# A change to a kernel

A Trainium2 kernel in Tile. Each change is traced through the code before it is run; then its result is given, and at the end why.

## The inputs

From the reference program:

~~~python
kernel_name = 'mk_conv_preact_d4_conv_nchw512_4be8a2'
~~~

The reference program's inputs, by name, type and shape:

~~~text
x: float32 [1, 512, 64, 64]
L0_conv_wq: float32 [512, 512]
L0_conv_wk: float32 [512, 512]
L0_conv_wv: float32 [512, 512]
L0_conv_wo: float32 [512, 512]
L1_conv_w_in: float32 [1024, 512]
L1_conv_b_in: float32 [1024]
L1_conv_dw_w: float32 [896, 1, 7, 7]
L1_conv_dw_b: float32 [896]
L1_conv_pw0_w: float32 [256, 128]
L1_conv_pw0_b: float32 [256]
L1_conv_pw1_w: float32 [512, 256]
L1_conv_pw1_b: float32 [512]
L1_conv_w_out: float32 [512, 512]
L1_conv_b_out: float32 [512]
L2_conv_w_in: float32 [1024, 512]
L2_conv_b_in: float32 [1024]
L2_conv_dw_w: float32 [896, 1, 7, 7]
L2_conv_dw_b: float32 [896]
L2_conv_pw0_w: float32 [256, 128]
L2_conv_pw0_b: float32 [256]
L2_conv_pw1_w: float32 [512, 256]
L2_conv_pw1_b: float32 [512]
L2_conv_w_out: float32 [512, 512]
L2_conv_b_out: float32 [512]
L3_conv_w_qkv: float32 [768, 512, 1, 1]
L3_conv_s_qkv: float32 [768]
L3_conv_b_qkv: float32 [768]
L3_conv_w_dw: float32 [768, 1, 5, 5]
L3_conv_s_dw: float32 [768]
L3_conv_b_dw: float32 [768]
L3_conv_w_pw: float32 [768]
L3_conv_s_pw: float32 [768]
L3_conv_b_pw: float32 [768]
L3_conv_g_norm: float32 [512]
L3_conv_bt_norm: float32 [512]
L3_conv_w_proj: float32 [512, 512, 1, 1]
L3_conv_s_proj: float32 [512]
L3_conv_b_proj: float32 [512]
~~~

## The kernel

This version passes the check below. Parts that the changes do not touch are left out, as marked.

~~~python
import math
from contextlib import ExitStack
import concourse.bass as bass
import concourse.tile as tile
from concourse import mybir
from concourse.bass import ts
from concourse.masks import make_identity
from concourse._compat import with_exitstack
FP = mybir.dt.float32
AF = mybir.ActivationFunctionType
ALU = mybir.AluOpType
AX = mybir.AxisListType
PSUM = bass.MemoryType.PSUM
P = 128
C = 512
NC = C // P
H = W = 64
N = H * W
BLK = 512
NB = N // BLK
ROWS = BLK // W
HEADS = 8
D = C // HEADS
GROUP = 16
GN_EPS = 1e-5
KS = 7
NDW = 7
KS3 = 5
NQKV = 6
L3_EPS = 1e-5
_VECS = []
for _l in ("L1", "L2"):
    _VECS += [
        (f"{_l}_conv_b_in", 8),
        (f"{_l}_conv_dw_b", 7),
        (f"{_l}_conv_pw0_b", 2),
        (f"{_l}_conv_pw1_b", 4),
        (f"{_l}_conv_b_out", 4),
    ]
for _v in ("s_qkv", "b_qkv"):
    _VECS.append((f"L3_conv_{_v}", 6))
for _v in ("g_norm", "bt_norm", "s_proj", "b_proj"):
    _VECS.append((f"L3_conv_{_v}", 4))
_VEC_AT, _at = {}, 0
for _v, _n in _VECS:
    _VEC_AT[_v] = (_at, _n)
    _at += _n
NVEC = _at
class _Form:
    def __init__(self, phy, phx, jy, by, bx, oy, ox):
        self.phy, self.phx, self.jy, self.by, self.bx, self.oy, self.ox = (
            phy, phx, jy, by, bx, oy, ox,
        )
        self.planes = phy * phx
        self.ch = 32 // self.planes
        self.rows, self.w = H // phy, W // phx
        self.half = self.rows // 2
# ... lines 58 to 60 left out
        self.rounds = BLK // self.n
        self.nr = 16 // self.ch
FORM = _Form(2, 4, 2, 2, 3, (-1, -2), (-1, -1, -1, -1))
FORM3 = _Form(4, 4, 2, 1, 2, (0, 0, -1, -1), (0, 0, -1, -1))
def _group_params(nc, small, psum, stats, gmask):
    mv = small.tile([P, NC, 2], FP, tag="gn_mv", name="gn_mv")
    for c in range(NC):
        nc.vector.bn_aggr(mv[:, c, :], stats[:, c, :, :].rearrange("p b s -> p (b s)"))
    ps = psum.tile([P, BLK], FP, tag="mm", name="gn_ps")
    nc.tensor.matmul(ps[:, 0:NC], gmask, mv[:, :, 0], start=True, stop=True)
    mean = small.tile([P, NC], FP, tag="gn_mean", name="gn_mean")
    nc.vector.tensor_copy(mean, ps[:, 0:NC])
    d = small.tile([P, NC], FP, tag="gn_d", name="gn_d")
    nc.vector.tensor_sub(d, mv[:, :, 0], mean)
    nc.vector.tensor_mul(d, d, d)
    nc.vector.tensor_add(d, d, mv[:, :, 1])
    ps = psum.tile([P, BLK], FP, tag="mm", name="gn_ps")
    nc.tensor.matmul(ps[:, 0:NC], gmask, d, start=True, stop=True)
    a = small.tile([P, NC], FP, tag="gn_a", name="gn_a")
    nc.vector.tensor_scalar(a, ps[:, 0:NC], GN_EPS, None, ALU.add)
    s = small.tile([P, NC], FP, tag="gn_s", name="gn_s")
    nc.scalar.activation(s, a, AF.Sqrt)
    r = small.tile([P, NC], FP, tag="gn_r", name="gn_r")
    nc.vector.reciprocal(r, s)
    t = small.tile([P, NC], FP, tag="gn_t", name="gn_t")
    nc.vector.tensor_mul(t, r, r)
    nc.vector.tensor_mul(t, t, a)
    nc.vector.tensor_scalar(t, t, -0.5, 1.5, ALU.mult, ALU.add)
    nc.vector.tensor_mul(r, r, t)
    return mean, r
@with_exitstack
def trunk_kernel(ctx: ExitStack, tc: tile.TileContext, a: dict, out: bass.AP):
    nc = tc.nc
    base = ctx.enter_context(tc.tile_pool(name="base", bufs=1))
    small = ctx.enter_context(tc.tile_pool(name="small", bufs=1))
    X = base.tile([P, NC, N], FP, tag="X", name="X")
# ... lines 97 to 100 left out
    vec = base.tile([P, NVEC], FP, tag="vec", name="vec")
    nc.gpsimd.dma_start(out=vec, in_=a["vecs"])
    def vcol(name, i):
        at, n = _VEC_AT[name]
        return vec[:, at + i : at + i + 1]
    def vall(name):
        at, n = _VEC_AT[name]
        return vec[:, at : at + n]
    ident = base.tile([P, P], FP, tag="ident", name="ident")
    make_identity(nc, ident)
    gmask = base.tile([P, P], FP, tag="gmask", name="gmask")
    nc.gpsimd.memset(gmask, 1.0 / GROUP)
    for cm, step, first in ((1, -GROUP, 0), (-1, GROUP, GROUP - 1)):
# ... lines 114 to 122 left out
    neg2 = base.tile([D, 1], FP, tag="neg2", name="neg2")
    nc.vector.memset(neg2, -2.0)
    def new_stats():
        return small.tile([P, NC, NB, 6], FP, tag="stats", name="stats")
    dram = ctx.enter_context(tc.tile_pool(name="dram", bufs=1, space=bass.MemoryType.DRAM))
    F = [dram.tile([P, FORM.planes, FORM.plane], FP, tag=f"F{i}", name=f"F{i}") for i in range(NDW)]
    F3 = [
        dram.tile([P, FORM3.planes, FORM3.plane], FP, tag=f"G{i}", name=f"G{i}")
# ... lines 131 to 135 left out
def _attention_general(tc, a, X, O, ident, neg2):
    nc = tc.nc
    scale = D ** -0.5
    gain_in = 1.0 / math.sqrt(C)
    KR = 97
    NT = N // P
    QT = BLK // P
    with tc.tile_pool(name="att1", bufs=1) as p1, tc.tile_pool(
        name="att2", bufs=2
    ) as p2, tc.tile_pool(name="pt", bufs=4) as ptp, tc.tile_pool(
        name="ps_s", bufs=4, space=PSUM
    ) as ps_s, tc.tile_pool(name="ps_av", bufs=2, space=PSUM) as ps_av, tc.tile_pool(
        name="ps_mm", bufs=2, space=PSUM
    ) as ps_mm:
        qa = p1.tile([KR, N], FP, tag="qa", name="qa")
        ka = p1.tile([KR, N], FP, tag="ka", name="ka")
# ... lines 152 to 155 left out
        V = p1.tile([P, NT, 3 * D], FP, tag="V", name="V")
        nc.gpsimd.memset(V[:, :, D : 2 * D], 1.0)
        def project(h):
            w = p1.tile([P, NC, P], FP, tag="wqk", name=f"wqk{h}")
            nc.sync.dma_start(out=w, in_=a["L0_wqk"][h])
            for b in range(NB):
                cols = ts(b, BLK)
                ps = ps_mm.tile([P, BLK], FP, tag="mm", name="ps_qk")
                for c in range(NC):
                    nc.tensor.matmul(
                        ps, w[:, c, :], X[:, c, cols], start=(c == 0), stop=(c == NC - 1)
                    )
                nc.scalar.activation(qa[0:D, cols], ps[0:D, :], AF.Copy, scale=2 * scale * gain_in)
                nc.vector.tensor_scalar(ka[0:D, cols], ps[D:P, :], gain_in, None, ALU.mult)
                sq = p2.tile([D, BLK], FP, tag="sq", name="sq")
                nc.scalar.activation(sq, qa[0:D, cols], AF.Square)
                psa = ps_mm.tile([P, BLK], FP, tag="mm", name="ps_a")
                nc.tensor.matmul(psa[0:1, :], neg2, sq, start=True, stop=True)
                nc.vector.tensor_copy(qa[96:97, cols], psa[0:1, :])
                nc.scalar.copy(ka[64:65, cols], psa[0:1, :])
        def values(pair):
            w = p1.tile([P, NC, P], FP, tag="wv", name=f"wv{pair}")
            nc.sync.dma_start(out=w, in_=a["L0_wv"][pair])
            for g in range(NT // QT):
                ps = ps_mm.tile([P, BLK], FP, tag="mm", name="ps_v")
# ... lines 181 to 195 left out
        def largest(b):
            psm = ps_mm.tile([P, BLK], FP, tag="mm", name="ps_m")
            for i in range(QT):
                t = b * QT + i
                mx = p2.tile([P, NB], FP, tag="mx", name="mx")
                for j in range(NB):
                    ps = ps_s.tile([P, BLK], FP, tag="s", name="ps_s1")
# ... lines 203 to 206 left out
                m = p2.tile([P, 1], FP, tag="m", name="m")
# ... lines 208 to 211 left out
        def attend(h, b):
            pair, odd = divmod(h, 2)
            cols = ts(b, BLK)
            av = ps_av.tile([P, BLK], FP, tag="av", name="av")
            pts = {}
            def score(t):
                ps = ps_s.tile([P, BLK], FP, tag="s", name="ps_s2")
                nc.tensor.matmul(ps, ka[:, ts(t, P)], qa[:, cols], start=True, stop=True)
                pts[t] = ptp.tile([P, BLK], FP, tag="pt", name="pt")
                nc.scalar.activation(pts[t], ps, AF.Exp)
# ... lines 222 to 235 left out
            rd = p2.tile([P, BLK], FP, tag="rd", name="rd")
# ... lines 237 to 260 left out
SUM_LOW, SUM_HIGH = 1e-20, 1e30
def _attention_pairs(tc, a, X, QO, gmask, small, new_stats, okay):
    nc = tc.nc
    scale = D ** -0.5
    gain_in = 1.0 / math.sqrt(C)
    NT = N // P
    QT = BLK // P
    AHEAD = 2
    with tc.tile_pool(name="att1", bufs=1) as p1, tc.tile_pool(
        name="att2", bufs=2
    ) as p2, tc.tile_pool(name="att3", bufs=3) as p3, tc.tile_pool(name="pt", bufs=5) as ptp, tc.tile_pool(
        name="ps_s", bufs=3, space=PSUM
    ) as ps_s, tc.tile_pool(name="ps_av", bufs=1, space=PSUM) as ps_av:
        class _Halves:
            def tile(self, shape, dtype, tag, name):
                return ps_s.tile([P, 2 * BLK], FP, tag="s", name=name)[:, 0:BLK]
        ps_mm = _Halves()
        _normalize(tc, X, gmask, small, ps_mm, new_stats)
        halves = p1.tile([P, 2], FP, tag="halves", name="halves")
# ... lines 280 to 282 left out
        ones = p1.tile([P, D], FP, tag="ones", name="ones")
        nc.vector.memset(ones, 1.0)
        good = p1.tile([P, BLK], FP, tag="good", name="good")
        nc.vector.memset(good, 1.0)
        K = p1.tile([P, N], FP, tag="K", name="K")
        V = p1.tile([P, NT, P], FP, tag="V", name="V")
        A = p1.tile([P, NT, 2], FP, tag="A", name="A")
        def project(pair):
            w = p1.tile([P, 3, NC, P], FP, tag="wqkv", name=f"wqkv{pair}")
            nc.sync.dma_start(out=w, in_=a["L0_wqkv"][pair])
            Q = QO[pair]
            psa = ps_mm.tile([P, BLK], FP, tag="mm", name="ps_a")
            for b in range(NB):
                cols = ts(b, BLK)
                for n in range(2):
                    ps = ps_s.tile([P, 2 * BLK], FP, tag="s", name="ps_qk")[:, 0:BLK]
                    for c in range(NC):
                        nc.tensor.matmul(
                            ps, w[:, n, c, :], X[:, c, cols], start=(c == 0), stop=(c == NC - 1)
                        )
                    if n == 0:
                        nc.scalar.activation(Q[:, cols], ps, AF.Copy, scale=2 * scale * gain_in)
                    else:
                        nc.vector.tensor_scalar(K[:, cols], ps, gain_in, None, ALU.mult)
                sq = p3.tile([P, BLK], FP, tag="row", name="sq")
                nc.scalar.activation(sq, Q[:, cols], AF.Square)
                ps = ps_s.tile([P, 2 * BLK], FP, tag="s", name="ps_v")[:, 0:BLK]
                for i in range(QT):
                    for c in range(NC):
                        nc.tensor.matmul(
                            ps[:, ts(i, P)],
                            X[:, c, ts(b * QT + i, P)],
                            w[:, 2, c, :],
                            start=(c == 0),
                            stop=(c == NC - 1),
                        )
                nc.vector.tensor_scalar(
                    V[:, ts(b, QT), :].rearrange("p t d -> p (t d)"), ps, gain_in, None, ALU.mult
                )
                for i in range(QT):
                    t = b * QT + i
                    nc.tensor.matmul(
                        psa[:, 2 * t : 2 * t + 2], sq[:, ts(i, P)], halves, start=True, stop=True
                    )
            nc.vector.tensor_copy(A.rearrange("p t h -> p (t h)"), psa[:, 0 : 2 * NT])
        def scores(pair, b, t):
            cols = ts(b, BLK)
            ps = ps_s.tile([P, 2 * BLK], FP, tag="s", name="ps_s")
            pt = ptp.tile([P, 2 * BLK], FP, tag="pt", name="pt")
# ... lines 332 to 346 left out
        def values(av, t, pt):
            for half in range(2):
                keys = slice(half * D, (half + 1) * D)
                for h in range(2):
                    rows = slice(h * D, (h + 1) * D)
                    nc.tensor.matmul(
                        av[half][rows, :], V[keys, t, rows], pt[keys, ts(h, BLK)],
                        start=(t == 0), stop=(t == NT - 1),
                    )
        def close(pair, b, av, acc):
            ps = ps_mm.tile([P, BLK], FP, tag="mm", name="ps_d")
# ... lines 358 to 361 left out
            rd = p3.tile([P, BLK], FP, tag="row", name="rd")
# ... lines 363 to 368 left out
        for pair in range(HEADS // 2):
            project(pair)
            done = None
            for b in range(NB):
                av = [
                    ps_av.tile([P, BLK], FP, tag=f"av{i}", name=f"av{i}") for i in range(2)
                ]
                acc = p2.tile([P, 2 * BLK], FP, tag="acc", name="acc")
# ... lines 377 to 392 left out
                avs = p3.tile([P, BLK], FP, tag="row", name="avs")
# ... lines 394 to 397 left out
        one = p1.tile([P, 1], FP, tag="one", name="one")
        nc.vector.tensor_reduce(one, good, AX.X, ALU.min)
        ps = ps_mm.tile([P, BLK], FP, tag="mm", name="ps_ok")
        nc.tensor.matmul(ps[0:1, 0:1], one, ones[:, 0:1], start=True, stop=True)
        nc.vector.tensor_scalar(okay, ps[0:1, 0:1], float(P), None, ALU.is_ge)
def _attention(tc, a, X, vcol, ident, gmask, neg2, small, new_stats):
    nc = tc.nc
    gain_out = 1.0 / math.sqrt(C)
    opool = tc.alloc_tile_pool(name="opool", bufs=1, side="right")
    O = [opool.tile([P, N], FP, tag=f"O{i}", name=f"O{i}") for i in range(NC)]
    okay = small.tile([1, 1], mybir.dt.int32, tag="okay", name="okay")
# ... lines 409 to 413 left out
    with tc.tile_pool(name="wo", bufs=1, side="right") as wop, tc.tile_pool(
        name="xin", bufs=2, side="right"
    ) as xinp, tc.tile_pool(name="ps_o", bufs=4, space=PSUM) as ps_o:
        wo = wop.tile([P, NC, C], FP, tag="wo", name="wo")
        nc.scalar.dma_start(out=wo, in_=a["L0_wo"])
        for b in range(NB):
            cols = ts(b, BLK)
            xin = xinp.tile([P, NC, BLK], FP, tag="xin", name="xin")
            for c in range(NC):
                nc.sync.dma_start(out=xin[:, c, :], in_=a["x"][c, :, cols])
            for o in range(NC):
                ps = ps_o.tile([P, BLK], FP, tag="o", name="ps_o")
# ... lines 426 to 435 left out
class _PlaneConv:
    def __init__(self, ctx, tc, form, F, tmp, psum, nl, bufs):
        nc = self.nc = tc.nc
        self.tc, self.f, self.F, self.tmp, self.psum, self.nl = tc, form, F, tmp, psum, nl
        f = form
        sp = ctx.enter_context(tc.tile_pool(name="pcv", bufs=1))
        self.sp3 = ctx.enter_context(tc.tile_pool(name="pcs", bufs=bufs))
        self.pair = 2 if f.n < 256 else 1
        self.out = {}
        for oy in sorted(set(f.oy)):
            for ox in sorted(set(f.ox)):
                for i in range(4 // len(set(f.oy)) // len(set(f.ox))):
                    t = sp.tile(
# ... lines 449 to 452 left out
        self.turned = sp.tile([P, f.n // 32, f.planes, 32], FP, tag="turned", name="turned")
    def matmul(self, *args, **kw):
        self.tc.keep_in_program_order(self.nc.tensor.matmul(*args, **kw))
    def pixels(self, x, k):
        f = self.f
        py, px = divmod(k * self.pair, f.phx)
        v = x.rearrange("p (r y w x) -> p y x r w", r=f.rows, y=f.phy, x=f.phx)
        return v[:, py, px : px + self.pair, :, :]
    def take(self, i, k, fill):
        f = self.f
        py, px = divmod(k * self.pair, f.phx)
# ... lines 464 to 473 left out
    def load(self, i, hf, wT, r):
        nc, f = self.nc, self.f
        nl = self.nl
        w = self.sp3.tile([P, nl, 4, f.by * f.bx, 32], FP, tag="T", name="T")
        nc.sync.dma_start(
            out=w.rearrange("p r g b m -> p r (g b m)"),
            in_=wT[i, r : r + nl].rearrange("r p x -> p r x"),
        )
        run = (f.half + f.by - 1) * f.fw
        S = self.sp3.tile([P, nl, 4, run], FP, tag="S", name="S")
        F = self.F[i]
        chan = f.planes * f.plane
        for j in range(4):
            rho, jy = divmod(j, f.jy)
            src = bass.AP(
                F.tensor,
                F.offset
                + (rho * f.nr + r) * 4 * f.ch * chan
                + (hf * f.half + jy * f.by) * f.fw,
                [[f.plane, 32], [f.ch * chan, 4 * nl], [1, run]],
            )
            nc.sync.dma_start(out=S[ts(j, 32)].rearrange("p r g n -> p (r g) n"), in_=src)
        return w, S
    def conv(self, i, hf, wT, leave, dst):
        nc, f = self.nc, self.f
        for r0 in range(0, f.nr, f.rounds):
            ps = [self.psum.tile([P, BLK], FP, tag="cv", name="ps_cv") for _ in range(2)]
            for r in range(r0, r0 + f.rounds):
                if r % self.nl == 0:
                    w, S = self.load(i, hf, wT, r)
                for b in range(f.by * f.bx):
                    by, bx = divmod(b, f.bx)
                    for rho in range(2):
                        rows = ts(rho, 64)
                        for g in range(4):
                            self.matmul(
                                ps[rho][ts(g, 32), ts(r - r0, f.n)].rearrange(
                                    "p (r w) -> p r w", w=f.w
                                ),
                                w[rows, r % self.nl, g, b, :],
                                S[rows, r % self.nl, g, :].rearrange(
                                    "p (r w) -> p r w", w=f.fw
                                )[:, by : by + f.half, bx : bx + f.w],
                                start=(b == 0),
                                stop=(b == f.by * f.bx - 1),
                            )
            for rho in range(2):
                self.leave(ps[rho], rho * f.nr + r0, leave)
        nb = f.n // 32
        for q in range(4):
            if f.phy == 4:
                out = dst[q].rearrange("p (r w x) -> p x r w", w=f.w, x=f.phx)
                turned = self.turned[:, :, ts(q, f.phx), :]
            else:
                out = dst[q].rearrange("p (r y w x) -> p y x r w", y=f.phy, w=f.w, x=f.phx)
                turned = self.turned[:, ts(q, nb // 4), :, :]
            nc.vector.transpose(out, turned.rearrange("p b l c -> p l b c"))
    def leave(self, ps, v0, leave):
        nc, f = self.nc, self.f
        e = self.tmp.tile([P, BLK], FP, tag="tmp", name="E")
        for r in range(f.rounds):
            leave(e[:, ts(r, f.n)], ps[:, ts(r, f.n)], v0 + r)
        c0 = v0 * f.ch
        nc.vector.transpose(
            self.turned[:, :, :, c0 : c0 + f.rounds * f.ch].rearrange(
                "p b l (r c) -> p r b l c", c=f.ch
            ),
            e.rearrange("p (r b l c) -> p r b l c", r=f.rounds, l=f.planes, c=f.ch),
        )
@with_exitstack
def _gated_convs(ctx, tc, a, X, vcol, gmask, small, new_stats, stats, F):
    nc = tc.nc
    wp = ctx.enter_context(tc.tile_pool(name="cw", bufs=1))
    w2p = ctx.enter_context(tc.tile_pool(name="cw2", bufs=6))
    tmp = ctx.enter_context(tc.tile_pool(name="ctmp", bufs=6))
    hp = ctx.enter_context(tc.tile_pool(name="ch", bufs=24))
    ps_mm = ctx.enter_context(tc.tile_pool(name="ps_mm", bufs=4, space=PSUM))
    ps_cv = ctx.enter_context(tc.tile_pool(name="ps_cv", bufs=4, space=PSUM))
    pc = _PlaneConv(ctx, tc, FORM, F, tmp, ps_cv, 1, 4)
    for layer in ("L1", "L2"):
        pre = f"{layer}_conv_"
        dwb = wp.tile([P, NDW, 2 * FORM.nr], FP, tag="dwb", name=f"dwb_{layer}")
        nc.sync.dma_start(out=dwb, in_=a[f"{layer}_dwb"])
        pw0 = wp.tile([P, 256], FP, tag="pw0", name=f"pw0_{layer}")
        nc.sync.dma_start(out=pw0, in_=a[f"{layer}_pw0"])
        pw1 = wp.tile([P, 2, 512], FP, tag="pw1", name=f"pw1_{layer}")
        nc.sync.dma_start(out=pw1, in_=a[f"{layer}_pw1"])
        def weights(name, i):
            t = w2p.tile([P, NC, P], FP, tag="w", name=f"{name}_{layer}")
            nc.sync.dma_start(out=t, in_=a[f"{layer}_{name}"][i])
            return t
        w_gate = wp.tile([P, NC, P], FP, tag="w_gate", name=f"w_gate_{layer}")
        nc.sync.dma_start(out=w_gate, in_=a[f"{layer}_w_in"][0])
        w_in = [weights("w_in", 1 + i) for i in range(4)]
        mean, rstd = _group_params(nc, small, ps_mm, stats, gmask)
        stats = new_stats()
        def normal(view, shape):
            xn = []
            for c in range(NC):
                t = tmp.tile([P, BLK], FP, tag="tmp", name="xn")
                nc.vector.tensor_scalar(
                    shape(t), view(X[:, c, :]), mean[:, c : c + 1], rstd[:, c : c + 1],
                    ALU.subtract, ALU.mult,
                )
                xn.append(t)
            return xn
        def product(w, hs):
            ps = ps_mm.tile([P, BLK], FP, tag="mm", name="ps")
            for c, h in enumerate(hs):
                pc.matmul(ps, w(c), h, start=(c == 0), stop=(c == len(hs) - 1))
            return ps
        def fused(chunks, k):
            xn = normal(
                lambda x: pc.pixels(x, k)[:, 0],
                lambda t: t.rearrange("p (r w) -> p r w", w=FORM.w),
            )
            for i in chunks:
                ps = product(lambda c: w_in[i][:, c, :], xn)
                pc.take(
                    i, k,
                    lambda dst: nc.scalar.activation(
                        dst[:, 0], ps.rearrange("p (r w) -> p r w", w=FORM.w), AF.Identity,
                        bias=vcol(pre + "b_in", 1 + i),
                    ),
                )
                if k == 7 and len(w_in) < NDW:
                    w_in.append(weights("w_in", 1 + len(w_in)))
        H0, H1, H2 = {}, {}, {}
        def finish(i, hf, d):
            for q in range(4):
                if i == 0:
                    xn = normal(lambda x: x[:, ts(4 * hf + q, BLK)], lambda t: t)
                    ps = product(lambda c: w_gate[:, c, :], xn)
                    bias = vcol(pre + "b_in", 0)
                    H0[q] = d[q]
                elif i < 3:
                    o = i - 1
                    ps = product(lambda c: pw0[:, ts(o, P)], [H0[q]])
                    bias = vcol(pre + "pw0_b", o)
                    H1[o, q] = d[q]
                else:
                    o = i - 3
                    ps = product(lambda c: pw1[:, c, ts(o, P)], [H1[0, q], H1[1, q]])
                    bias = vcol(pre + "pw1_b", o)
                    H2[o, q] = d[q]
                nc.vector.scalar_tensor_tensor(d[q], ps, bias, d[q], ALU.add, ALU.mult)
        def project(b, h2):
            for o in range(NC):
                ps = product(lambda c: w_out[o][:, c, :], h2)
                xs = X[:, o, ts(b, BLK)]
                nc.vector.scalar_tensor_tensor(
                    xs, ps, vcol(pre + "b_out", o), xs, ALU.add, ALU.add
                )
                nc.vector.bn_stats(stats[:, o, b, :], xs)
        made = [(chunks, k) for chunks in ((0, 1), (2, 3), (4, 5), (6,)) for k in range(8)]
        def fill(n):
            for _ in range(n):
                if made:
                    fused(*made.pop(0))
        fill(10)
        then = {0: 3, 1: 5, 2: 5, 3: 9}
        units = [(i, hf) for hf in range(2) for i in range(NDW)]
        last = None
        w_out = []
        waiting = []
        for k, (i, hf) in enumerate(units):
            d = [hp.tile([P, BLK], FP, tag="h", name=f"h{i}") for _ in range(4)]
            pc.conv(
                i, hf, a[f"{layer}_T"],
                lambda out, ps, r: nc.scalar.activation(
                    out, ps, AF.Identity, bias=dwb[:, i, r : r + 1]
                ),
                d,
            )
            if last:
                finish(*last)
                if last[0] == NDW - 1:
                    waiting = [(4 * last[1] + q, [H2[o, q] for o in range(NC)]) for q in range(4)]
            fill(then.get(k, 0))
            if k == 5:
                w_out = [weights("w_out", o) for o in range(NC)]
            if waiting and k > NDW:
                project(*waiting.pop(0))
            last = (i, hf, d)
        finish(*last)
        for q in range(4):
            project(4 + q, [H2[o, q] for o in range(NC)])
    return stats
@with_exitstack
def _linear_attention(ctx, tc, a, X, vcol, vall, ident, gmask, small, stats, F, out):
    nc = tc.nc
    pre = "L3_conv_"
    f = FORM3
    QT = BLK // P
    vcs = 1.0 / N
    lq = ctx.enter_context(tc.tile_pool(name="lq", bufs=1))
    w_proj = lq.tile([P, NC, C], FP, tag="w_proj", name="w_proj")
    nc.scalar.dma_start(out=w_proj, in_=a["L3_w_proj"])
    ksum = small.tile([P, NC, NB], FP, tag="ksum", name="ksum")
    def blocks(x):
        return x.rearrange("p (h r y w) -> p h y r w", h=2, r=f.half, y=f.phy)
    def plane_row(pool, i, hf, py):
        t = pool.tile([P, f.phx, f.half, f.fw], FP, tag="row", name="row")
        at = (hf * f.half - f.oy[py]) * f.fw
        nc.sync.dma_start(
            out=t.rearrange("p x r w -> p x (r w)"),
            in_=F[i][:, py * f.phx : (py + 1) * f.phx, at : at + f.half * f.fw],
        )
        return t
    def positive(dst, t, add):
        d = dst.rearrange("p (r w x) -> p x r w", r=f.half, x=f.phx)
        for x in range(f.phx):
            if x and f.ox[x] == f.ox[x - 1]:
                continue
            n = sum(o == f.ox[x] for o in f.ox)
            nc.vector.tensor_scalar(
                d[:, x : x + n], t[:, x : x + n, :, -f.ox[x] : -f.ox[x] + f.w],
                0.0, add, ALU.max, ALU.add,
            )
    with ExitStack() as st:
        wp = st.enter_context(tc.tile_pool(name="lw", bufs=1))
        w2p = st.enter_context(tc.tile_pool(name="lw2", bufs=4))
        tmp = st.enter_context(tc.tile_pool(name="ltmp", bufs=7))
        rowp = st.enter_context(tc.tile_pool(name="lrow", bufs=2))
        kvp = st.enter_context(tc.tile_pool(name="kv", bufs=33))
        ps_vk = st.enter_context(tc.tile_pool(name="ps_vk", bufs=1, space=PSUM))
        ps_mm = st.enter_context(tc.tile_pool(name="ps_mm", bufs=2, space=PSUM))
        ps_cv = st.enter_context(tc.tile_pool(name="ps_cv", bufs=2, space=PSUM))
        pc = _PlaneConv(st, tc, f, F, tmp, ps_cv, 2, 3)
        def weights(i):
            t = w2p.tile([P, NC, P], FP, tag="w", name="w_qkv")
            nc.sync.dma_start(out=t, in_=a["L3_w_qkv"][i])
            return t
        w_qkv = [weights(i) for i in range(4)]
        nr = 2 * f.nr
        vs = wp.tile([P, 5, NQKV, nr], FP, tag="vecs", name="L3_vecs")
        nc.scalar.dma_start(out=vs, in_=a["L3_vecs"])
        s_dw, b_dw, w_pw, s_pw, b_pw = (vs[:, n] for n in range(5))
        alpha = wp.tile([P, NQKV, nr], FP, tag="alpha", name="alpha")
        beta = wp.tile([P, NQKV, nr], FP, tag="beta", name="beta")
        nc.vector.tensor_mul(beta, w_pw, s_pw)
        nc.vector.tensor_mul(alpha, beta, s_dw)
        nc.vector.tensor_mul(beta, beta, b_dw)
        nc.vector.tensor_add(beta, beta, b_pw)
        eps = wp.tile([P, 1], FP, tag="eps", name="eps")
        nc.vector.memset(eps, L3_EPS)
        mean, rstd = _group_params(nc, small, ps_mm, stats, gmask)
        def product(w, hs):
            ps = ps_mm.tile([P, BLK], FP, tag="mm", name="ps")
            for c, h in enumerate(hs):
                pc.matmul(ps, w(c), h, start=(c == 0), stop=(c == len(hs) - 1))
            return ps
        def fused(p, k):
            xn = []
            for c in range(NC):
                t = tmp.tile([P, BLK], FP, tag="tmp", name="xn")
                nc.vector.tensor_scalar(
                    t.rearrange("p (n r w) -> p n r w", n=2, w=f.w),
                    pc.pixels(X[:, c, :], k),
                    mean[:, c : c + 1],
                    rstd[:, c : c + 1],
                    ALU.subtract,
                    ALU.mult,
                )
                xn.append(t)
            for i in (2 * p, 2 * p + 1):
                ps = product(lambda c: w_qkv[i][:, c, :], xn)
                pc.take(
                    i, k,
                    lambda dst: nc.scalar.activation(
                        dst, ps.rearrange("p (n r w) -> p n r w", n=2, w=f.w), AF.Identity,
                        bias=vcol(pre + "b_qkv", i), scale=vcol(pre + "s_qkv", i),
                    ),
                )
                if k == 7 and len(w_qkv) < NQKV:
                    w_qkv.append(weights(len(w_qkv)))
        made = [(p, k) for p in range(3) for k in range(8)]
        def fill(n):
            for _ in range(n):
                fused(*made.pop(0))
        def conv(i, hf):
            d = [kvp.tile([P, BLK], FP, tag="kv", name=f"agg{i}") for _ in range(4)]
            pc.conv(
                i, hf, a["L3_T"],
                lambda o, ps, r: nc.scalar.activation(
                    o, ps, AF.Relu if i < 2 else AF.Identity,
                    bias=beta[:, i, r : r + 1], scale=alpha[:, i, r : r + 1],
                ),
                d,
            )
            agg[i, hf] = d
        agg = {}
        vkp = [ps_vk.tile([P, C], FP, tag=f"vk{c}", name=f"vkp{c}") for c in range(NC)]
        pbias = small.tile([P, NC], FP, tag="pbias", name="pbias")
        def gather(hf, q):
            b = 4 * hf + q
            ks = []
            for i in range(2):
                t = kvp.tile([P, BLK], FP, tag="kv", name="k")
                positive(t, plane_row(rowp, NC + i, hf, q), 0.0)
                ks.append(t)
            ks += [agg[i, hf][q] for i in range(2)]
            v = [agg[2 + i, hf][q] for i in range(NC)]
            for c in range(NC):
                nc.vector.tensor_reduce(ksum[:, c, b : b + 1], ks[c], AX.X, ALU.add)
            def turn(src, t, name):
                ps = ps_mm.tile([P, BLK], FP, tag="mm", name="ps_t")
                for c in range(NC):
                    tc.keep_in_program_order(
                        nc.tensor.transpose(ps[:, ts(c, P)], src[c][:, ts(t, P)], ident)
                    )
                sb = tmp.tile([P, BLK], FP, tag="tmp", name=name)
                if name == "kT":
                    nc.scalar.activation(sb, ps, AF.Identity, bias=eps[:, 0:1])
                else:
                    nc.vector.tensor_copy(sb, ps)
                return sb
            def part(o):
                ps = product(lambda c: w_proj[:, c, ts(o, P)], v)
                t = tmp.tile([P, BLK], FP, tag="tmp", name="pv")
                nc.scalar.activation(
                    t, ps, AF.Identity, bias=pbias[:, o : o + 1], scale=vcol(pre + "s_proj", o)
                )
                xs = blocks(X[:, o, :])[:, hf, q]
                nc.gpsimd.tensor_tensor(
                    xs, xs, t.rearrange("p (r w) -> p r w", r=f.half), ALU.add
                )
            for t in range(QT):
                kT, vT = turn(ks, t, "kT"), turn(v, t, "vT")
                part(t)
                for c in range(NC):
                    pc.matmul(
                        vkp[c],
                        vT[:, ts(c, P)],
                        kT,
                        start=(b == 0 and t == 0),
                        stop=(b == NB - 1 and t == QT - 1),
                    )
        fill(10)
        conv(0, 0)
        fill(4)
        conv(1, 0)
        fill(4)
        conv(2, 0)
        fill(6)
        ps = ps_mm.tile([P, BLK], FP, tag="mm", name="ps_pb")
        for o in range(NC):
            for c in range(NC):
                pc.matmul(
                    ps[:, o : o + 1],
                    w_proj[:, c, ts(o, P)],
                    vcol(pre + "bt_norm", c),
                    start=(c == 0),
                    stop=(c == NC - 1),
                )
        nc.vector.tensor_mul(pbias, ps[:, 0:NC], vall(pre + "s_proj"))
        nc.vector.tensor_add(pbias, pbias, vall(pre + "b_proj"))
        for i in range(3, NQKV):
            conv(i, 0)
        for q in range(4):
            gather(0, q)
            if q < 3:
                conv(2 * q, 1)
                conv(2 * q + 1, 1)
        for q in range(4):
            gather(1, q)
        vk = []
        for c in range(NC):
            t = kvp.tile([P, BLK], FP, tag="kv", name="vk")
            nc.scalar.activation(t, vkp[c], AF.Copy, scale=vcs)
            vk.append(t)
            nc.vector.tensor_scalar(
                w_proj[:, c, :], w_proj[:, c, :], vcol(pre + "g_norm", c), None, ALU.mult
            )
        ps = []
        for d in range(NC):
            pool, tag = (ps_mm, "mm") if d < 2 else (ps_cv, "cv")
            ps.append(pool.tile([P, BLK], FP, tag=tag, name="ps_M"))
            for c in range(NC):
                pc.matmul(
                    ps[d], vk[c][:, ts(d, P)], w_proj[:, c, :], start=(c == 0), stop=(c == NC - 1)
                )
        M = w_proj
        for d in range(NC):
            nc.scalar.copy(M[:, d, :], ps[d])
    with tc.tile_pool(name="le", bufs=1) as ep, tc.tile_pool(name="lqb", bufs=3) as qp, tc.tile_pool(
        name="lo", bufs=3
    ) as op, tc.tile_pool(name="lrow", bufs=4) as rowp, tc.tile_pool(name="ps_e", bufs=4, space=PSUM) as ps_e, tc.tile_pool(
        name="ps_z", bufs=2, space=PSUM
    ) as ps_z:
        km = ep.tile([P, NC], FP, tag="km", name="km")
        nc.vector.tensor_reduce(km, ksum, AX.X, ALU.add)
        nc.vector.tensor_scalar(km, km, 1.0 / N, L3_EPS, ALU.mult, ALU.add)
        kmb = ep.tile([P, NC, P], FP, tag="kmb", name="kmb")
        nc.vector.tensor_copy(kmb, km.unsqueeze(2).to_broadcast([P, NC, P]))
        for b in range(NB):
            hf, py = divmod(b, f.phy)
            q = qp.tile([P, NC, BLK], FP, tag="q", name="q")
            for d in range(NC):
                positive(q[:, d, :], plane_row(rowp, d, hf, py), L3_EPS)
            psz = ps_z.tile([P, BLK], FP, tag="z", name="ps_z")
# ... lines 875 to 878 left out
            rz = op.tile([P, BLK], FP, tag="rz", name="rz")
            nc.vector.tensor_scalar(rz, psz, L3_EPS, None, ALU.add)
            nc.vector.reciprocal(rz, rz)
            for o in range(NC):
                ps = ps_e.tile([P, BLK], FP, tag="e", name="ps_y")
# ... lines 884 to 887 left out
                y = op.tile([P, BLK], FP, tag="y", name="y")
# ... lines 889 to 895 left out
def kernel(**inputs):
# ... lines 897 to 900 left out
    def chunks(m):
        return m.reshape(m.shape[0] // P, P, *m.shape[1:]).swapaxes(0, 1)
    def cols(v):
        return v.reshape(-1, P).T
    def taps(w, form):
        n, k, _ = w.shape
        f = form
        rows = w.reshape(n // P, 2, f.nr, 4, f.ch, k, k)
        T = np.zeros(
            (n // P, f.nr, 2, f.jy, f.ch, f.planes, 4, f.by, f.bx, f.planes, f.ch), w.dtype
        )
        for jy, pin, by, bx, pout in np.ndindex(f.jy, f.planes, f.by, f.bx, f.planes):
            (py, px), (yo, xo) = divmod(pin, f.phx), divmod(pout, f.phx)
            y = f.phy * (f.by * jy + by + f.oy[py]) + py - yo + k // 2
            x = f.phx * (bx + f.ox[px]) + px - xo + k // 2
            if 0 <= y < k and 0 <= x < k:
                for ch in range(f.ch):
                    T[:, :, :, jy, ch, pin, :, by, bx, pout, ch] = rows[
                        :, :, :, :, ch, y, x
                    ].swapaxes(1, 2)
        return T.reshape(n // P, f.nr, P, -1)
    def order(form):
        f = form
        p = np.arange(P).reshape(2 * f.nr, 4, f.ch)
        return p.transpose(1, 0, 2).reshape(P)
    def permuted(v, orders):
        return np.concatenate([v[P * i : P * (i + 1)][o] for i, o in enumerate(orders)])
    def spread(v, form):
        f = form
        v = v.reshape(-1, 2 * f.nr, 4, f.ch).transpose(2, 3, 0, 1)
        v = np.repeat(v[:, None], f.planes, axis=1)
        return v.reshape(P, -1, 2 * f.nr)
    given = [np.arange(P)] + NDW * [np.argsort(order(FORM))]
    o3, same = order(FORM3), np.arange(P)
    given3 = [same, same, o3, o3, same, same]
    taken3 = [o[o3] for o in given3[2:]]
    orders = {"b_in": given, "s_qkv": given3, "b_qkv": given3, "g_norm": taken3, "bt_norm": taken3}
    def vec(name):
        o = orders.get(name.split("_conv_")[1])
        return permuted(g[name], o) if o else g[name]
    wq, wk, wv = (g[f"L0_conv_w{n}"] for n in "qkv")
    arrays = {
        "x": g["x"].reshape(NC, P, N),
        "vecs": np.concatenate([cols(vec(name)) for name, _ in _VECS], axis=1),
        "L0_wqk": np.stack(
            [
                chunks(np.concatenate([wq[ts_], wk[ts_]], axis=0).T)
                for ts_ in (slice(h * D, (h + 1) * D) for h in range(HEADS))
            ]
        ),
        "L0_wqkv": np.stack(
            [
                np.stack([chunks(w[p * P : (p + 1) * P].T) for w in (wq, wk, wv)], axis=1)
                for p in range(HEADS // 2)
            ]
        ),
        "L0_wv": np.stack([chunks(wv[p * P : (p + 1) * P].T) for p in range(HEADS // 2)]),
        "L0_wo": chunks(g["L0_conv_wo"].T),
        "L3_T": taps(permuted(g["L3_conv_w_dw"][:, 0], given3), FORM3),
        "L3_vecs": np.stack(
            [
                spread(permuted(g[f"L3_conv_{v}"], given3), FORM3)
                for v in ("s_dw", "b_dw", "w_pw", "s_pw", "b_pw")
            ],
            axis=1,
        ),
        "L3_w_proj": chunks(permuted(g["L3_conv_w_proj"].reshape(C, C).T, taken3)),
    }
    w_qkv = chunks(permuted(g["L3_conv_w_qkv"].reshape(768, C), given3).T)
    arrays["L3_w_qkv"] = np.stack([w_qkv[:, :, P * i : P * (i + 1)] for i in range(NQKV)])
    for l in ("L1", "L2"):
        w_in = chunks(permuted(g[f"{l}_conv_w_in"], given).T)
        arrays[f"{l}_w_in"] = np.stack([w_in[:, :, P * i : P * (i + 1)] for i in range(8)])
        arrays[f"{l}_T"] = taps(permuted(g[f"{l}_conv_dw_w"][:, 0], given[1:]), FORM)
        arrays[f"{l}_dwb"] = spread(permuted(g[f"{l}_conv_dw_b"], given[1:]), FORM)
        arrays[f"{l}_pw0"] = g[f"{l}_conv_pw0_w"].T
        arrays[f"{l}_pw1"] = chunks(g[f"{l}_conv_pw1_w"].T)
        w_out = chunks(g[f"{l}_conv_w_out"].T)
        arrays[f"{l}_w_out"] = np.stack([w_out[:, :, P * i : P * (i + 1)] for i in range(NC)])
    arrays = {f"in_{k}_dram": np.ascontiguousarray(v) for k, v in arrays.items()}
    nc = bacc.Bacc("TRN2", target_bir_lowering=False, num_devices=1)
    aps = {
        k[3:-5]: nc.dram_tensor(k, v.shape, mybir.dt.from_np(v.dtype), kind="ExternalInput").ap()
        for k, v in arrays.items()
    }
    out = nc.dram_tensor("out_0_dram", (NC, P, N), FP, kind="ExternalOutput").ap()
    with tile.TileContext(nc) as tc:
        trunk_kernel(tc, aps, out)
    r = run_bass_kernel_spmd(nc, [arrays], core_ids=[0])
    y = r.results[0]["out_0_dram"].reshape(C, 2, 4, H // 8, W)
    return y.transpose(0, 1, 3, 2, 4).reshape(1, C, H, W)
~~~

## The check

Each version is built for the chip and then run in the instruction-level simulator with its race detector on. The run must end, and the outputs must be finite and agree with the reference within bounds. A version can fail by a data race, a semaphore race, a deadlock, NaN or inf, wrong values, a read of memory that it has not written, or a refusal by the build. The simulator fills memory that was never written with NaN and refuses most reads of bytes that still belong to an earlier tile. Tile gives a tile its slot at its first write; tiles of one tag take their slots in the order in which the code first writes them, while other ready work may be reordered; a deadlock over slots is found when the kernel is built.

## Change 1, to the kernel above

~~~diff
--- before.py
+++ after.py
@@ -37,7 +37,7 @@
         (f"{_l}_conv_pw1_b", 4),
         (f"{_l}_conv_b_out", 4),
     ]
-for _v in ("s_qkv", "b_qkv"):
+for _v in ("s_qkv", "b_qkv", "s_dw", "b_dw", "w_pw", "s_pw", "b_pw"):
     _VECS.append((f"L3_conv_{_v}", 6))
 for _v in ("g_norm", "bt_norm", "s_proj", "b_proj"):
     _VECS.append((f"L3_conv_{_v}", 4))
@@ -494,7 +494,7 @@
             )
             nc.sync.dma_start(out=S[ts(j, 32)].rearrange("p r g n -> p (r g) n"), in_=src)
         return w, S
-    def conv(self, i, hf, wT, leave, dst):
+    def conv(self, i, hf, wT, finish, dst):
         nc, f = self.nc, self.f
         for r0 in range(0, f.nr, f.rounds):
             ps = [self.psum.tile([P, BLK], FP, tag="cv", name="ps_cv") for _ in range(2)]
@@ -518,7 +518,17 @@
                                 stop=(b == f.by * f.bx - 1),
                             )
             for rho in range(2):
-                self.leave(ps[rho], rho * f.nr + r0, leave)
+                c0 = (rho * f.nr + r0) * f.ch
+                nc.vector.transpose(
+                    self.turned[:, :, :, c0 : c0 + f.rounds * f.ch].rearrange(
+                        "p b l (r c) -> p r b l c", c=f.ch
+                    ),
+                    ps[rho].rearrange(
+                        "p (r b l c) -> p r b l c", r=f.rounds, l=f.planes, c=f.ch
+                    ),
+                )
+            if r0 == 0:
+                yield
         nb = f.n // 32
         for q in range(4):
             if f.phy == 4:
@@ -528,18 +538,8 @@
                 out = dst[q].rearrange("p (r y w x) -> p y x r w", y=f.phy, w=f.w, x=f.phx)
                 turned = self.turned[:, ts(q, nb // 4), :, :]
             nc.vector.transpose(out, turned.rearrange("p b l c -> p l b c"))
-    def leave(self, ps, v0, leave):
-        nc, f = self.nc, self.f
-        e = self.tmp.tile([P, BLK], FP, tag="tmp", name="E")
-        for r in range(f.rounds):
-            leave(e[:, ts(r, f.n)], ps[:, ts(r, f.n)], v0 + r)
-        c0 = v0 * f.ch
-        nc.vector.transpose(
-            self.turned[:, :, :, c0 : c0 + f.rounds * f.ch].rearrange(
-                "p b l (r c) -> p r b l c", c=f.ch
-            ),
-            e.rearrange("p (r b l c) -> p r b l c", r=f.rounds, l=f.planes, c=f.ch),
-        )
+            finish(dst[q])
+        yield
 @with_exitstack
 def _gated_convs(ctx, tc, a, X, vcol, gmask, small, new_stats, stats, F):
     nc = tc.nc
@@ -552,8 +552,6 @@
     pc = _PlaneConv(ctx, tc, FORM, F, tmp, ps_cv, 1, 4)
     for layer in ("L1", "L2"):
         pre = f"{layer}_conv_"
-        dwb = wp.tile([P, NDW, 2 * FORM.nr], FP, tag="dwb", name=f"dwb_{layer}")
-        nc.sync.dma_start(out=dwb, in_=a[f"{layer}_dwb"])
         pw0 = wp.tile([P, 256], FP, tag="pw0", name=f"pw0_{layer}")
         nc.sync.dma_start(out=pw0, in_=a[f"{layer}_pw0"])
         pw1 = wp.tile([P, 2, 512], FP, tag="pw1", name=f"pw1_{layer}")
@@ -599,8 +597,8 @@
                 if k == 7 and len(w_in) < NDW:
                     w_in.append(weights("w_in", 1 + len(w_in)))
         H0, H1, H2 = {}, {}, {}
-        def finish(i, hf, d):
-            for q in range(4):
+        def finish(i, hf, d, qs):
+            for q in qs:
                 if i == 0:
                     xn = normal(lambda x: x[:, ts(4 * hf + q, BLK)], lambda t: t)
                     ps = product(lambda c: w_gate[:, c, :], xn)
@@ -631,31 +629,28 @@
                 if made:
                     fused(*made.pop(0))
         fill(10)
-        then = {0: 3, 1: 5, 2: 5, 3: 9}
+        then = {0: (2, 2), 1: (2, 2), 2: (2, 2), 3: (3, 3), 4: (2, 2)}
         units = [(i, hf) for hf in range(2) for i in range(NDW)]
         last = None
         w_out = []
         waiting = []
         for k, (i, hf) in enumerate(units):
             d = [hp.tile([P, BLK], FP, tag="h", name=f"h{i}") for _ in range(4)]
-            pc.conv(
-                i, hf, a[f"{layer}_T"],
-                lambda out, ps, r: nc.scalar.activation(
-                    out, ps, AF.Identity, bias=dwb[:, i, r : r + 1]
-                ),
-                d,
-            )
-            if last:
-                finish(*last)
-                if last[0] == NDW - 1:
-                    waiting = [(4 * last[1] + q, [H2[o, q] for o in range(NC)]) for q in range(4)]
-            fill(then.get(k, 0))
+            def bias(t):
+                nc.scalar.activation(t, t, AF.Identity, bias=vcol(pre + "dw_b", i))
+            for part, _ in enumerate(pc.conv(i, hf, a[f"{layer}_T"], bias, d)):
+                if last:
+                    finish(*last, (2 * part, 2 * part + 1))
+                fill(then.get(k, (0, 0))[part])
+                if part == 0 and waiting and k > NDW:
+                    project(*waiting.pop(0))
+            if last and last[0] == NDW - 1:
+                waiting = [(4 * last[1] + q, [H2[o, q] for o in range(NC)]) for q in range(4)]
             if k == 5:
                 w_out = [weights("w_out", o) for o in range(NC)]
-            if waiting and k > NDW:
-                project(*waiting.pop(0))
             last = (i, hf, d)
-        finish(*last)
+        assert not made
+        finish(*last, range(4))
         for q in range(4):
             project(4 + q, [H2[o, q] for o in range(NC)])
     return stats
@@ -705,16 +700,12 @@
             nc.sync.dma_start(out=t, in_=a["L3_w_qkv"][i])
             return t
         w_qkv = [weights(i) for i in range(4)]
-        nr = 2 * f.nr
-        vs = wp.tile([P, 5, NQKV, nr], FP, tag="vecs", name="L3_vecs")
-        nc.scalar.dma_start(out=vs, in_=a["L3_vecs"])
-        s_dw, b_dw, w_pw, s_pw, b_pw = (vs[:, n] for n in range(5))
-        alpha = wp.tile([P, NQKV, nr], FP, tag="alpha", name="alpha")
-        beta = wp.tile([P, NQKV, nr], FP, tag="beta", name="beta")
-        nc.vector.tensor_mul(beta, w_pw, s_pw)
-        nc.vector.tensor_mul(alpha, beta, s_dw)
-        nc.vector.tensor_mul(beta, beta, b_dw)
-        nc.vector.tensor_add(beta, beta, b_pw)
+        alpha = wp.tile([P, NQKV], FP, tag="alpha", name="alpha")
+        beta = wp.tile([P, NQKV], FP, tag="beta", name="beta")
+        nc.vector.tensor_mul(beta, vall(pre + "w_pw"), vall(pre + "s_pw"))
+        nc.vector.tensor_mul(alpha, beta, vall(pre + "s_dw"))
+        nc.vector.tensor_mul(beta, beta, vall(pre + "b_dw"))
+        nc.vector.tensor_add(beta, beta, vall(pre + "b_pw"))
         eps = wp.tile([P, 1], FP, tag="eps", name="eps")
         nc.vector.memset(eps, L3_EPS)
         mean, rstd = _group_params(nc, small, ps_mm, stats, gmask)
@@ -752,16 +743,21 @@
             for _ in range(n):
                 fused(*made.pop(0))
         def conv(i, hf):
-            d = [kvp.tile([P, BLK], FP, tag="kv", name=f"agg{i}") for _ in range(4)]
-            pc.conv(
-                i, hf, a["L3_T"],
-                lambda o, ps, r: nc.scalar.activation(
-                    o, ps, AF.Relu if i < 2 else AF.Identity,
-                    bias=beta[:, i, r : r + 1], scale=alpha[:, i, r : r + 1],
-                ),
-                d,
-            )
-            agg[i, hf] = d
+            agg[i, hf] = [kvp.tile([P, BLK], FP, tag="kv", name=f"agg{i}") for _ in range(4)]
+            def affine(t):
+                nc.scalar.activation(
+                    t, t, AF.Relu if i < 2 else AF.Identity,
+                    bias=beta[:, i : i + 1], scale=alpha[:, i : i + 1],
+                )
+            return pc.conv(i, hf, a["L3_T"], affine, agg[i, hf])
+        def convs(units, between):
+            between = list(between)
+            for u in units:
+                for _ in conv(*u):
+                    if between:
+                        between.pop(0)()
+            for f in between:
+                f()
         agg = {}
         vkp = [ps_vk.tile([P, C], FP, tag=f"vk{c}", name=f"vkp{c}") for c in range(NC)]
         pbias = small.tile([P, NC], FP, tag="pbias", name="pbias")
@@ -798,7 +794,7 @@
                 nc.gpsimd.tensor_tensor(
                     xs, xs, t.rearrange("p (r w) -> p r w", r=f.half), ALU.add
                 )
-            for t in range(QT):
+            def step(t):
                 kT, vT = turn(ks, t, "kT"), turn(v, t, "vT")
                 part(t)
                 for c in range(NC):
@@ -809,13 +805,10 @@
                         start=(b == 0 and t == 0),
                         stop=(b == NB - 1 and t == QT - 1),
                     )
+            return [lambda t=t: step(t) for t in range(QT)]
         fill(10)
-        conv(0, 0)
-        fill(4)
-        conv(1, 0)
-        fill(4)
-        conv(2, 0)
-        fill(6)
+        convs([(0, 0), (1, 0)], [lambda: fill(2)] * 4)
+        convs([(2, 0), (3, 0)], [lambda: fill(2)] * 3)
         ps = ps_mm.tile([P, BLK], FP, tag="mm", name="ps_pb")
         for o in range(NC):
             for c in range(NC):
@@ -828,15 +821,11 @@
                 )
         nc.vector.tensor_mul(pbias, ps[:, 0:NC], vall(pre + "s_proj"))
         nc.vector.tensor_add(pbias, pbias, vall(pre + "b_proj"))
-        for i in range(3, NQKV):
-            conv(i, 0)
+        convs([(4, 0), (5, 0)], [])
+        for q, units in enumerate(((0,), (1, 2), (3,), (4, 5))):
+            convs([(i, 1) for i in units], gather(0, q))
         for q in range(4):
-            gather(0, q)
-            if q < 3:
-                conv(2 * q, 1)
-                conv(2 * q + 1, 1)
-        for q in range(4):
-            gather(1, q)
+            convs([], gather(1, q))
         vk = []
         for c in range(NC):
             t = kvp.tile([P, BLK], FP, tag="kv", name="vk")
@@ -925,16 +914,13 @@
         return p.transpose(1, 0, 2).reshape(P)
     def permuted(v, orders):
         return np.concatenate([v[P * i : P * (i + 1)][o] for i, o in enumerate(orders)])
-    def spread(v, form):
-        f = form
-        v = v.reshape(-1, 2 * f.nr, 4, f.ch).transpose(2, 3, 0, 1)
-        v = np.repeat(v[:, None], f.planes, axis=1)
-        return v.reshape(P, -1, 2 * f.nr)
     given = [np.arange(P)] + NDW * [np.argsort(order(FORM))]
     o3, same = order(FORM3), np.arange(P)
     given3 = [same, same, o3, o3, same, same]
     taken3 = [o[o3] for o in given3[2:]]
-    orders = {"b_in": given, "s_qkv": given3, "b_qkv": given3, "g_norm": taken3, "bt_norm": taken3}
+    agg3 = [o[o3] for o in given3]
+    orders = {v: agg3 for v in ("s_dw", "b_dw", "w_pw", "s_pw", "b_pw")}
+    orders |= {"b_in": given, "s_qkv": given3, "b_qkv": given3, "g_norm": taken3, "bt_norm": taken3}
     def vec(name):
         o = orders.get(name.split("_conv_")[1])
         return permuted(g[name], o) if o else g[name]
@@ -957,13 +943,6 @@
         "L0_wv": np.stack([chunks(wv[p * P : (p + 1) * P].T) for p in range(HEADS // 2)]),
         "L0_wo": chunks(g["L0_conv_wo"].T),
         "L3_T": taps(permuted(g["L3_conv_w_dw"][:, 0], given3), FORM3),
-        "L3_vecs": np.stack(
-            [
-                spread(permuted(g[f"L3_conv_{v}"], given3), FORM3)
-                for v in ("s_dw", "b_dw", "w_pw", "s_pw", "b_pw")
-            ],
-            axis=1,
-        ),
         "L3_w_proj": chunks(permuted(g["L3_conv_w_proj"].reshape(C, C).T, taken3)),
     }
     w_qkv = chunks(permuted(g["L3_conv_w_qkv"].reshape(768, C), given3).T)
@@ -972,7 +951,6 @@
         w_in = chunks(permuted(g[f"{l}_conv_w_in"], given).T)
         arrays[f"{l}_w_in"] = np.stack([w_in[:, :, P * i : P * (i + 1)] for i in range(8)])
         arrays[f"{l}_T"] = taps(permuted(g[f"{l}_conv_dw_w"][:, 0], given[1:]), FORM)
-        arrays[f"{l}_dwb"] = spread(permuted(g[f"{l}_conv_dw_b"], given[1:]), FORM)
         arrays[f"{l}_pw0"] = g[f"{l}_conv_pw0_w"].T
         arrays[f"{l}_pw1"] = chunks(g[f"{l}_conv_pw1_w"].T)
         w_out = chunks(g[f"{l}_conv_w_out"].T)
~~~

### Trace

1. Hunks in order.
 - `_VECS`: five more L3 names of 6 columns each; tile `vec` and the array `vecs` widen by 30 columns.
 - `conv`: becomes a generator; `nc.vector.transpose` reads the PSUM tile `ps[rho]` (tag `cv`) into `self.turned`; `finish(dst[q])` follows each output transpose; yields after `r0 == 0` and at the end.
 - `leave` and its tile `E` (tag `tmp`) go.
 - `_gated_convs`: `dwb` goes; `finish` takes `qs`; `then` holds pairs; `bias(t)` is in place on the `h` tiles; `project` moves to part 0.
 - `_linear_attention`: `L3_vecs` goes; `alpha` and `beta` become [P, 6]; `conv` returns the generator; `convs` is new; `gather` returns four step closures.
 - Host: `spread`, `L3_vecs` and `L*_dwb` go; `agg3` enters `orders`.

2. Vector columns. 2 × 25 + 12 + 16 = 78 columns become 108. `_VEC_AT` is filled by the same walk as `np.concatenate([cols(vec(name)) ...])`, so offsets agree. `"L1_conv_dw_b".split("_conv_")[1]` is `dw_b`, not the new key `b_dw`, so it stays in natural order. Every new name was already read from `g` under that name. The DMA into `vec` precedes every `vall`. `alpha` and `beta` are formed by the same four products.

3. Does the bias, now applied after both transposes, meet the right channel? FORM has 8 planes, ch 4, nr 4; FORM3 has 16 planes, ch 2, nr 8; in both, 2·nr·ch = 32. PSUM partition g·32 + plane·ch + c in round v goes to `turned[pixel, b, plane, v·ch + c]`, and the second transpose puts it on partition g·32 + v·ch + c. The removed `spread` gave round v, group g, channel c the permuted entry v·4ch + g·ch + c, and `order(form)` at g·32 + v·ch + c is exactly that number. For L1 and L2 the entry is `argsort(order)` of it, which is g·32 + v·ch + c: natural order, as `vcol(pre + "dw_b", i)` holds. For L3 it is `given3[i][o3[π]]`, which is `agg3`. A partition carries one channel, so a per-partition affine commutes with the transposes. Values agree.

4. Is the PSUM operand legal? VectorE is the reader and the PSUM tile is its only tensor input; output goes to SBUF. The Trainium skill's PSUM page lets VectorE read any dtype at element alignment and caps an instruction at one PSUM tensor input. fp32 and full bank alignment satisfy both. The VectorE page's transpose table names SBUF as the DVE path's destination, which holds here. The access pattern equals the one used on `e`. All 512 columns are written: FORM has n = 256 and two rounds, FORM3 four rounds of 128, all four quadrants through `g`.

5. Generator trips. FORM: r0 = 0, 2; FORM3: r0 = 0, 4. Each gives exactly two yields, so `then.get(k, (0, 0))[part]` indexes 0 and 1. After the yield, r = 4 with nl = 2 satisfies `r % self.nl == 0`, so `w, S` are reloaded. Closures: `bias` reads the loop's `i`, but the generator is exhausted in that iteration; `affine` binds the parameter `i`. `for f in between` makes `f` local to `convs` alone, so `part`'s `f.half` keeps the form.

6. Are the planes F written before conv loads them? Gated counts: 10 at start, 14 after k=0, 18 after k=1, 22 after k=2, 28 after k=3, 32 after k=4. Conv 2 needs 16, conv 4 needs 24, conv 6 needs 32. All hold and `assert not made` is met. L3: 10 + 4·2 = 18 before conv 2 (needs 16), then 3·2 gives 24 before conv 4. No early read.

7. Slots of tag `h` (24). Tightest is k=7: units 1 to 6 hold 24. `finish(6, hf 0)` with `(0, 1)` comes between conv's halves and releases four H1 tiles (`H1[0, q]`, `H1[1, q]`), and the four `d` tiles are first written only afterwards. Could a wait for other slots deadlock, since matmuls keep program order? The remaining `(2, 3)` matmuls stand after conv 7's matmuls, which do not need `d`; and they stand before conv 8. No cycle. At k=8, 16 H2 tiles + 4 + 4 = 24, with `project` releasing four at part 0. Later trips are lower: k=9 gives 8 + 12 = 20.

8. Split dependencies. `finish` at i=1 reads `H0[q]` from the previous unit, all four done by then. `waiting` is built after both parts, so H2 is complete. At k=8 `project(0)` writes X block 0 while the gate of hf=1 reads blocks 4 to 7; `fused` finished at k=4. Weight slots (6): `w_in[6]` is last used at k=4, and `w_out` is loaded after k=5's conv.

9. Slots of tag `kv` (33). q=0: 24 aggregates + 2 k tiles + 4 for conv (0,1) = 30, then 8 release: 22. q=1: +2, +8 = 32, then 24. q=2: 26, 30, then 22. q=3: 24, 32, then 24. The second half adds 2 at a time. No write needs a slot held by a later step.

10. PSUM in L3: four `vk`, two `mm`, two `cv` banks, 8 in all. `vkp` groups stay open across conv matmuls, but conv writes only `cv` banks, so no `start` clears their bits. Steps run with b and t in the old order, so `start` and `stop` fall on first and last. `cv` tiles are drained by the transpose before each yield. `turned` is reused by one conv at a time; its accesses are ordinary tile accesses that Tile orders.

11. Space. `vec` goes from 320 to 448 padded bytes. In `_attention_pairs` the printed tiles are: X and O 131072, K and V 32768, A 256, `wqkv` 6144, `halves` and `one` 64, `ones` 256, `good` 2048, `row` 6144, `acc` 8192, `pt` 20480, giving 207424. Base adds 1504 and `small` about 1184: 210112 against about 212,800. `_attention_general` prints about 211712 with its small `mx` and `m`; its omitted lines prevent a final total. The growth is 128 bytes. Later phases lose `dwb` or the 1920-byte `vs`.

12. Weighing. No fault is established. The riskiest access is the DVE transpose straight out of `ps[rho]`, closed by VectorE's right to read fp32 PSUM with a single PSUM input; next the channel order, closed by `agg3 = [o[o3] for o in given3]`. The residue is attention space in unseen lines. The forecast is a pass.

Verdict before the run: it passes the check (chance of passing: 85 in 100).

### Result

The version passed the check.

## Why change 1 passed

A near version deadlocked:

~~~text
DeadlockException: Deadlock detected!
Tile agg4_46580 (needed by I-46777, InstStreamTranspose from kernel.py::540) is waiting for a slot of tag 'kv' of pool 'kv' (bufs=33); all of that tag's slots are held by agg0_44242, agg0_44243, agg0_45637, agg0_45638, agg0_45639, agg0_45640, agg1_44506, agg1_44507, agg1_45865, agg1_45866, agg1_45867, agg1_45868, agg2_44770, agg2_44771, agg2_46107, agg2_46108, agg2_46109, agg2_46110, agg3_45034, agg3_45035, agg3_46335, agg3_46336, agg3_46337, agg3_46338, agg4_45273, agg4_45274, agg4_46577, agg4_46578, agg4_46579, agg5_45449, agg5_45450, k_46563, k_46568.
[cut]
~~~

From that version to this one:

~~~diff
--- before.py
+++ after.py
@@ -823,9 +823,6 @@
         nc.vector.tensor_add(pbias, pbias, vall(pre + "b_proj"))
         convs([(4, 0), (5, 0)], [])
-        for q in range(4):
-            if q < 3:
-                convs([(2 * q, 1), (2 * q + 1, 1)], gather(0, q))
-            else:
-                convs([], gather(0, q))
+        for q, units in enumerate(((0,), (1, 2), (3,), (4, 5))):
+            convs([(i, 1) for i in units], gather(0, q))
         for q in range(4):
             convs([], gather(1, q))
~~~

The deciding place is tag `kv`, `bufs=33`. A convolution first writes its four `agg` tiles after its second batch of matmuls; a gather frees eight tiles only with its last `step`.

Counting held tiles in this version: 24 + 2 + 4 = 30, then 22; 22 + 2 + 8 = 32, then 24; 24 + 2 + 4 = 30, then 22; 22 + 2 + 8 = 32. `enumerate(((0,), (1, 2), (3,), (4, 5)))` therefore never needs a 34th slot.

The near version put two units beside each of the first three gathers. Gather 2 began with 12 first-half and 16 second-half tiles; two `k` tiles made 30, and `agg4` needed 34. The message lists exactly that: 12, 16, two `k_` and three new `agg4`, with `agg4_46580` waiting in the output transpose.

Earlier excesses there (34 and 36) fell in a pair's second unit, likely harmless since only matmuls needing no `kv` slot preceded the last step. In the first unit, the missing output transpose keeps `turned` busy, so conv (5,1) likely cannot drain its two `cv` banks, and the ordered matmuls of the freeing step stay behind it.

The message confirms the slot count; the order of the matmuls is read from `keep_in_program_order` in the code. The build found the cycle, so nothing reached a chip.

The trace in hindsight. The forecast was right. Step 9 decided it: its trips 30, 22, 32, 24, 30, 22, 32, 24 recount exactly against 33, and its closing line names the danger the near version met. It leaves out the four later `vk` tiles, which come after the gathers have released theirs. Two sentences are false, both without effect on the verdict. Step 7 says that later trips are lower, but at k=13 units 1 to 5 of the second half hold 20 `h` tiles and the four new ones make 24 again, which is exactly the limit. Step 2 speaks of four products, though the last of the four operations is `tensor_add`. Step 11 rested on left-out lines for the attention space; the pass settles that the build found room. Step 4's transpose from PSUM is settled for the simulator only.

To carry over. When convolutions are interleaved with steps that free tiles of the same tag, count the held tiles at each first write, and check whether the freeing step stands behind ordered matmuls that cannot proceed until that write is done.
